# A change to a kernel

A Trainium2 kernel in raw Bass. Each change is traced through the code before it is run; then its result is given, and at the end why.

## The inputs

From the reference program:

~~~python
kernel_name = 'mk_flamingo_gated_d2_seqx_r2_78be30'
~~~

The reference program's inputs, by name, type and shape:

~~~text
x: float32 [8, 100, 512]
ctx_1024: float32 [8, 722, 512]
g_xattn: float32 [2]
g_ffn: float32 [2]
L0_xattn_wq_w: float32 [512, 512]
L0_xattn_wk_w: float32 [512, 512]
L0_xattn_wv_w: float32 [512, 512]
L0_xattn_dense_w: float32 [512, 512]
L0_xattn_wq_b: float32 [512]
L0_xattn_wk_b: float32 [512]
L0_xattn_wv_b: float32 [512]
L0_xattn_dense_b: float32 [512]
L0_ffn_w_gate: float32 [2048, 512]
L0_ffn_w_up: float32 [2048, 512]
L0_ffn_w_down: float32 [512, 2048]
L1_xattn_Wq: float32 [512, 512]
L1_xattn_bq: float32 [512]
L1_xattn_Wk: float32 [512, 512]
L1_xattn_bk: float32 [512]
L1_xattn_Wv: float32 [512, 512]
L1_xattn_bv: float32 [512]
L1_xattn_Wo: float32 [512, 512]
L1_xattn_bo: float32 [512]
L1_xattn_w1: float32 [64, 3]
L1_xattn_b1: float32 [64]
L1_xattn_w2: float32 [64, 64]
L1_xattn_b2: float32 [64]
L1_xattn_w3: float32 [1, 64]
L1_xattn_b3: float32 [1]
L1_ffn_gate_w: float32 [8, 512]
L1_ffn_w_gate: float32 [8, 2048, 512]
L1_ffn_w_up: float32 [8, 2048, 512]
L1_ffn_w_down: float32 [8, 512, 2048]
~~~

## The kernel

This version passes the check below. Parts that the changes do not touch are left out, as marked.

~~~python
from contextlib import ExitStack
import concourse.bass as bass
from concourse import mybir
F32 = mybir.dt.float32
F32R = mybir.dt.float32r
BF16 = mybir.dt.bfloat16
ALU = mybir.AluOpType
ACT = mybir.ActivationFunctionType
AX = mybir.AxisListType.X
P = 128
NB, NQ, D = 8, 100, 512
NK = 722
NH, DH = 16, 32
DC = D // P
HPC = P // DH
KC = (NK + P - 1) // P
# ... lines 17 to 21 left out
BANK = 512
INNER = 2048
NE = 8
CAP = NQ // NE * 2
# ... lines 26 to 30 left out
FREE = 1
# ... lines 32 to 34 left out
def one(ap, i):
    return ap[:, bass.ds(i, 1)]
# ... lines 37 to 40 left out
class Mem:
# ... lines 42 to 48 left out
    def sb(self, name, shape, dt=F32):
        return self.ctx.enter_context(self.nc.sbuf_tensor(f"{self.tag}_{name}", shape, dt))
    def ps(self, name, shape, dt=F32):
        return self.ctx.enter_context(self.nc.psum_tensor(f"{self.tag}_{name}", shape, dt))
# ... lines 53 to 65 left out
        self.before, self.n, self.base = self.n, 0, 0
# ... lines 67 to 70 left out
def setup_stage(nc, S, x, g_xattn, g_ffn, following):
    with ExitStack() as ctx:
# ... lines 73 to 75 left out
        with nc.Block() as block:
            @block.sync
            def _(sp):
                sp.dma_start(gates[:, 0:2], spread(g_xattn, P)).then_inc(x_in, 16)
                sp.dma_start(gates[:, 2:4], spread(g_ffn, P)).then_inc(x_in, 16)
                sp.dma_start(S.X[0:NQ], x.rearrange("b q d -> q b d")).then_inc(x_in, 16)
# ... lines 82 to 84 left out
            def _(pool):
                nc.gpsimd.memset(S.ident[:], 0.0).then_inc(ident_zero, 1)
# ... lines 87 to 91 left out
            def _(dve):
                dve.wait_ge(ident_done, 1)
                nc.vector.tensor_copy(S.identb[:], S.ident[:]).then_inc(gates_done, 1)
            @block.scalar
            def _(act):
                act.wait_ge(x_in, 48)
                nc.scalar.activation(S.tanh_g[:], gates[:], ACT.Tanh).then_inc(gates_done, 1)
def attention_stage(nc, S, layer, ctx_dram, wq, bq, wk, bk, wv, bv, wo, bo, mlp=None, following=()):
    L1 = mlp is not None
    tag = f"at{layer}"
    with ExitStack() as ctx:
        m = Mem(nc, ctx, tag)
        sb, ps, sem = m.sb, m.ps, m.sem
# ... lines 105 to 134 left out
        if L1:
            w1, b1, w2, b2, w3, b3 = mlp
# ... lines 137 to 151 left out
        tb = ps("tb", [P, 2, BANK])
        ob = ps("ob", [P, BANK])
# ... lines 154 to 158 left out
        small_in, ctx_in, dve_own = (sem(n) for n in ("small_in", "ctx_in", "dve_own"))
        var_ready, std_ready, pre_done = (sem(n) for n in ("var_ready", "std_ready", "pre_done"))
# ... lines 161 to 193 left out
        with nc.Block() as block:
            @block.sync
            def _(sp):
# ... lines 197 to 203 left out
                if L1:
# ... lines 205 to 208 left out
                    sp.dma_start(b2_col[:], b2.rearrange("(d a) -> d a", a=1), allow_slow_non_contiguous=True).then_inc(small_in, 16)
# ... lines 210 to 213 left out
                for half in range(2):
                    sp.wait_ge(q_out, DC * (half + 1))
                    for b in range(QB):
                        sp.dma_start(q_dram[half * QB + b].rearrange("p (c q) -> p c q", c=DC), Q_half[half][:, b]).then_inc(q_stored, 16)
                sp.wait_ge(q_stored, 16 * NB)
                def load_queries(b):
                    sp.dma_start(QT[:].rearrange("p c q -> p (c q)"), q_dram[bass.ds(b, 1)].rearrange("a p n -> p (a n)")).then_inc(q_in, 16)
# ... lines 221 to 224 left out
                with sp.Fori(0, NB - 1) as b:
                    sp.wait_ge(front_mm, b * NF + KC)
# ... lines 227 to 232 left out
            def _(pe):
                pe.sem_inc(pT_mm1, FREE)
                pe.sem_inc(pv_mm, FREE)
                pe.sem_inc(xnT_mm, 2 * FREE)
# ... lines 237 to 249 left out
                with pe.Fori(0, NB // 2) as b2:
                    for r in range(2):
                        pe.wait_ge(xn_ready, b2 * 2 + r + 1)
                        pe.wait_ge(xnT_ready, FREE + b2 * 2 + max(r - 1, 0))
# ... lines 254 to 257 left out
                if L1:
                    pe.wait_ge(small_in, 16 * NSMALL)
                    nc.tensor.transpose(mb[0:DM, 0:DM], w2_nat[:], S.ident[0:DM, 0:DM]).then_inc(w2_mm, 1)
                pe.wait_ge(wT_copied, DC)
                pe.wait_ge(xnT_ready, FREE + NB)
                for g in range(QG):
# ... lines 264 to 267 left out
                    half, o = g // DC, g % DC
# ... lines 269 to 276 left out
                def front(b, g, part, first=False):
# ... lines 278 to 289 left out
                    else:
                        if g == KC and part == 0:
                            pe.wait_ge(front_out, b * NF + KC)
                        o, half = (g - KC) // 2, (g - KC) % 2
# ... lines 294 to 299 left out
                def batch(b, final):
                    def next_front(step):
                        if not final:
                            for g, part in FRONT.get(step, ()):
                                front(b + 1, g, part)
# ... lines 305 to 326 left out
                    def transpose_probs(h):
                        pe.wait_ge(exp_done, b * NH + h + 1)
                        for half, mm in enumerate((pT_mm0, pT_mm1)):
                            if h == 0:
                                pe.wait_ge(v_act if half == 0 else v_dve, b * 3 + 3)
                            else:
                                pe.wait_ge(pT_act if half == 0 else pT_dve, FREE + b * NH + h)
# ... lines 334 to 349 left out
                    def transpose_rdenom():
                        pe.wait_ge(rd_ready, b + 1)
                        nc.tensor.transpose(mb[0:NH, 0:NQ], rdenom[0:NQ, :], S.ident[0:NQ, 0:NQ]).then_inc(rdT_mm, 1)
# ... lines 353 to 417 left out
            def _(act):
                act.sem_inc(pT_act, FREE)
                act.sem_inc(xnT_ready, FREE)
                if L1:
                    act.sem_inc(square_act, FREE)
                    act.sem_inc(square_dve, FREE)
                def weights_out(n, wT):
                    for i in range(DC):
                        act.wait_ge(wT_mm, DC * n + i + 1)
                        nc.scalar.copy(wT[:, i, :], wide[:, i, :]).then_inc(wT_copied if n in (0, 3) else whigh_ready, 1)
                weights_out(0, wqT)
                act.wait_ge(var_ready, 1)
                nc.scalar.activation(std[0:NQ, :], std[0:NQ, :], ACT.Sqrt).then_inc(std_ready, 1)
                with act.Fori(0, NB // 2) as b2:
                    for r in range(2):
                        act.wait_ge(xnT_mm, 2 * FREE + b2 * 2 + r + 1)
                        nc.scalar.copy(xnT.rearrange("p c (b r q) -> p b r c q", r=2, q=NQ)[:, bass.ds(b2, 1), r],
                                       tb[:, r, 0:DC * NQ].rearrange("p (a c q) -> p a c q", a=1, c=DC)).then_inc(xnT_ready, 1)
# ... lines 436 to 438 left out
                def front(b, g, first=False):
# ... lines 440 to 446 left out
                    else:
                        o, half = (g - KC) // 2, (g - KC) % 2
                        nc.scalar.activation(KT[:, 0, o, half * KHALF:(half + 1) * KHALF], bank[:, 0:KHALF], ACT.Identity,
                                             bias=bias_k[:, o:o + 1], accum_out=ksum[:, o, half:half + 1]).then_inc(high_done, 1)
                def batch(b, final):
                    def next_front(step):
                        if not final:
                            for g in front_units(step):
                                front(b + 1, g)
                    def values_out(j):
                        act.wait_ge(v_mm, b * KC + j + 1)
                        nc.scalar.copy(V[0:sizes[j], j, :], tb[0:sizes[j], j % 2, :]).then_inc(v_act, 1)
# ... lines 459 to 516 left out
            def _(pool):
# ... lines 518 to 530 left out
                nc.gpsimd.affine_select(out=head_rows[:], in_=head_rows[:], compare_op=ALU.is_ge, fill=0.0, base=0,
                                        pattern=[[1, D]], channel_multiplier=-DH).then_inc(rows_own, 1)
                pool.wait_ge(rows_own, 2)
                nc.gpsimd.affine_select(out=head_rows[:], in_=head_rows[:], compare_op=ALU.is_ge, fill=0.0, base=DH - 1,
                                        pattern=[[-1, D]], channel_multiplier=DH).then_inc(rows_own, 1)
                pool.wait_ge(xn_ready, NB)
                pool.wait_ge(pre_done, 1)
                nc.gpsimd.tensor_tensor(S.X[0:NQ], S.X[0:NQ], bias_o[0:NQ, :].unsqueeze(1).broadcast_to([NQ, NB, D]), ALU.add).then_inc(bias_added, 1)
            @block.vector
            def _(dve):
                dve.sem_inc(pT_dve, FREE)
                dve.sem_inc(x_done, FREE)
# ... lines 543 to 549 left out
                nc.vector.tensor_scalar(std[0:NQ, :], mean_var[0:NQ, :, 1], LN_EPS, None, ALU.add).then_inc(var_ready, 1)
                dve.wait_ge(std_ready, 1)
                link(nc.vector.reciprocal(rstd[0:NQ, :], std[0:NQ, :]))
                with dve.Fori(0, NB // 2) as b2:
                    for r in range(2):
                        b = b2 * 2 + r
                        dve.wait_ge(xnT_mm, b2 * 2 + r + 1)
                        nc.vector.tensor_scalar(xn[0:NQ, r, :].unsqueeze(1), one(S.X[0:NQ], b), one(mean_var[0:NQ], b)[:, :, 0:1].rearrange("p a c -> p (a c)"),
                                                one(rstd[0:NQ], b), ALU.subtract, ALU.mult).then_inc(xn_ready, 1)
# ... lines 559 to 565 left out
                for g in range(QG):
                    half, o = g // DC, g % DC
# ... lines 568 to 570 left out
                    if g == DC:
                        last = nc.vector.tensor_scalar(bias_o[:], bias_o[:], S.tanh_g[:, layer:layer + 1], None, ALU.mult)
# ... lines 573 to 583 left out
                def front(b, g):
                    dve.wait_ge(high_done, b * NF + g + 1)
                    bank = wide[:, g % 4, :]
                    if g < KC:
# ... lines 588 to 590 left out
                    else:
                        o, half = (g - KC) // 2, (g - KC) % 2
                        k = slice(half * KHALF, (half + 1) * KHALF)
                        nc.vector.scalar_tensor_tensor(out=KT[:, 1, o, k], in0=bank[:, 0:KHALF], scalar=bias_k[:, o:o + 1],
                                                       in1=KT[:, 0, o, k].bitcast(F32), op0=ALU.add, op1=ALU.subtract).then_inc(front_out, 1)
                        r = g - KC - 1
# ... lines 597 to 605 left out
                def batch(b, final):
                    def next_front(step):
                        if not final:
                            for g in front_units(step):
                                front(b + 1, g)
                    def values_out(j):
                        dve.wait_ge(v_mm, b * KC + j + 1)
                        nc.vector.tensor_copy(V[0:sizes[j], j, :], tb[0:sizes[j], j % 2, :]).then_inc(v_dve, 1)
                    def probsT_out(h):
                        dve.wait_ge(pT_mm1, FREE + b * NH + h + 1)
                        nc.vector.tensor_scalar(probsT[:, h % 2, HALVES[0]:KC, :], tb[:, 1, 0:HALVES[1] * NQ].rearrange("p (j q) -> p j q", j=HALVES[1]),
# ... lines 617 to 627 left out
                    if not L1:
                        for h in range(NH + LAG + 1):
                            if h == NH + 3:
                                spread_out()
                            if h == 2:
                                for j in range(1, KC, 2):
                                    values_out(j)
                            if h < NH:
                                dve.wait_ge(score_mm, b * NH + h + 1)
                                nc.vector.tensor_reduce(neg_max[0:NQ, h:h + 1].unsqueeze(2), wide[0:NQ, 2 * (h % 2):2 * (h % 2) + 2, 0:KHALF],
# ... lines 638 to 644 left out
                            if h < NH + 3:
                                next_front(h - NH)
                    else:
# ... lines 648 to 651 left out
                        for h in range(NH + 1):
# ... lines 653 to 658 left out
                                dve.wait_ge(score_out, b * NH + h)
                                nc.vector.tensor_scalar(neg_max[0:NQ, h - 1:h], maxs[0:NQ, h - 1:h], -1.0, None, ALU.mult).then_inc(max_ready, 1)
                            if h % 2 == 0 and h >= 2:
                                square(h - 2)
                            if h == 3:
                                link(nc.vector.tensor_reduce(ksum1[:], ksum[:], axis=AX, op=ALU.add))
                                link(nc.vector.tensor_tensor(qk4[:].unsqueeze(1), one(qsum[:], b), ksum1[:].unsqueeze(1), ALU.mult))
# ... lines 666 to 672 stand in the diff
                        link(nc.vector.reciprocal(denom1[0:NQ, :], denom1[0:NQ, :]))
# ... lines 674 to 684 stand in the diff
                        for h in range(NH):
                            if h == NH - 2:
                                invert_denom()
                            probsT_out(h)
                            if h == NH - 1:
                                rdenT_out()
                            next_front(h - 1)
                        spread_out()
                    dve.wait_ge(pv_mm, FREE + b + 1)
                    link(nc.vector.tensor_tensor(OT[:], ob[:, 0:DC * NQ].rearrange("p (c q) -> p c q", c=DC), OT[:], ALU.mult))
                    nc.vector.tensor_tensor(OT[:], OT[:], bias_v[:].unsqueeze(2).broadcast_to([P, DC, NQ]), ALU.add).then_inc(ot_ready, 1)
                    if L1:
                        next_front(NH - 1)
                        next_front(NH)
                    else:
                        next_front(3)
                    dve.wait_ge(y_mm, b + 1)
                    dve.wait_ge(bias_added, 1)
                    xb = one(S.X[0:NQ], b)
                    nc.vector.scalar_tensor_tensor(out=xb, in0=ob[0:NQ, :].unsqueeze(1), scalar=S.tanh_g[0:NQ, layer:layer + 1], in1=xb,
                                                   op0=ALU.mult, op1=ALU.add).then_inc(x_done, 1)
                    if not L1:
                        next_front(4)
# ... lines 708 to 710 left out
                if L1:
                    dve.wait_ge(q_out, QG)
                    for half in range(2):
                        last = nc.vector.tensor_reduce(qsum[:, half * QB:(half + 1) * QB], Q_half[half], axis=AX, op=ALU.add)
# ... lines 715 to 717 left out
                with dve.Fori(0, NB - 1) as b:
# ... lines 719 to 722 left out
class State:
# ... lines 724 to 727 left out
    def place(self, n):
        return self.room[:, n * DC * D:(n + 1) * DC * D].rearrange("p (o i) -> p o i", o=DC)
def square(w):
    return w.rearrange("(o p) i -> p o i", p=P)
def start_state(nc, ctx):
    S = State()
    m = Mem(nc, ctx, "all")
    S.X = m.sb("x", [P, NB, D])
    S.ident = m.sb("ident", [P, P])
    S.identb = m.sb("identb", [P, P], BF16)
    S.ones = m.sb("ones", [P, P])
    S.room = m.sb("room", [P, NH * NK])
    S.room_in = [m.sem(f"room_in{n}") for n in range(3)]
    S.loads = [0, 0, 0]
    S.tanh_g = m.sb("tanh_g", [P, 4])
    return S
def quantised_stage(nc, S, w_gate, w_up, w_down, following):
    with ExitStack() as ctx:
        m = Mem(nc, ctx, "ffn0")
        sb, ps, sem = m.sb, m.ps, m.sem
        RB = INNER // P
        PIECE = 4 * D
        w_f = [S.room[:, 0:RB * D], sb("w_odd", [P, RB * D])]
        w_f.append(w_f[0])
        tern = sb("tern", [P, 2, RB * D], BF16)
        gateT = sb("gateT", [P, DC, INNER], BF16)
        upT = sb("upT", [P, DC, INNER], BF16)
        downT = sb("downT", [P, RB, D], BF16)
# ... lines 756 to 759 left out
        xn, xq = sb("xn", [P, D]), sb("xq", [P, D], BF16)
# ... lines 761 to 763 left out
        sg, hid, hz = sb("sg", [P, 2, BANK]), sb("hid", [P, INNER]), sb("hz", [P, INNER])
# ... lines 765 to 768 left out
        tbank = [ps(f"tbank{i}", [P, 2 * BANK], BF16) for i in range(2)]
        gu = ps("gu", [P, 4, BANK])
        ob = ps("ob", [P, BANK])
        mb = ps("mb", [P, BANK])
        gate_in = list(S.loads)
        w_in = [sem(f"w_in{i}") for i in range(3)]
        (abs_done, part_sum, sum_mm, tern_ready, wT_mm, wT_act, wT_dve, dve_own, var_ready, std_ready) = (sem(n) for n in (
            "abs_done", "part_sum", "sum_mm", "tern_ready", "wT_mm", "wT_act", "wT_dve", "dve_own", "var_ready", "std_ready"))
# ... lines 777 to 785 left out
        with nc.Block() as block:
            @block.sync
            def _(sp):
                sp.dma_start(S.place(3), square(w_gate[3 * D:4 * D])).then_inc(w_in[0], 16)
                sp.dma_start(w_f[1][:].rearrange("p (o i) -> p o i", i=D), w_up.rearrange("(o p) i -> p o i", p=P)).then_inc(w_in[1], 16)
# ... lines 791 to 849 left out
            def _(act):
                act.sem_inc(hqT_out, FREE)
                def weights_out(n, k):
                    act.wait_ge(wT_mm, NT * n + k + 1)
                    nc.scalar.copy(matrix_part(n, k), tbank[k % 2][:]).then_inc(wT_act, 1)
# ... lines 855 to 869 left out
                act.wait_ge(var_ready, 1)
                nc.scalar.activation(std[0:NQ, :], std[0:NQ, :], ACT.Sqrt).then_inc(std_ready, 1)
                def hidden(b):
                    act.wait_ge(xqT_mm, b + 1)
                    nc.scalar.copy(xqT[:], tbank[0][:, 0:DC * P].rearrange("p (c k) -> p c k", c=DC)[:, :, 0:NQ]).then_inc(xqT_ready, 1)
# ... lines 875 to 879 left out
                def down(b):
                    for half in range(2):
                        act.wait_ge(hqT_mm, 2 * b + half + 1)
                        if half == 0:
                            act.wait_ge(y_mm, FREE + b)
                        nc.scalar.copy(hqT[:, 8 * half:8 * half + 8, :], tbank[half][:, 0:8 * NQ].rearrange("p (k q) -> p k q", k=8)).then_inc(hqT_out, 1)
# ... lines 886 to 891 left out
            def _(dve):
                dve.sem_inc(x_done, FREE)
                dve.sem_inc(y_mm, FREE)
                dve.sem_inc(h_part, FREE)
# ... lines 896 to 921 left out
                nc.vector.tensor_scalar(std[0:NQ, :], mean_var[0:NQ, :, 1], LN_EPS, None, ALU.add).then_inc(var_ready, 1)
                dve.wait_ge(std_ready, 1)
# ... lines 924 to 928 left out
                def quantise_rows(b):
                    link(nc.vector.tensor_scalar(xn[0:NQ, :].unsqueeze(1), one(S.X[0:NQ], b),
                                                 one(mean_var[0:NQ], b)[:, :, 0:1].rearrange("p a c -> p (a c)"),
                                                 one(rstd[0:NQ], b), ALU.subtract, ALU.mult))
# ... lines 933 to 937 left out
                def hidden_part(b, n):
                    dve.wait_ge(step_ready, b + 1)
                    dve.wait_ge(silu_done, b * NPC + n + 1)
                    nc.vector.scalar_tensor_tensor(out=hid[0:NQ, n * BANK:(n + 1) * BANK], in0=gu[0:NQ, 2 * (n % 2) + 1, :],
                                                   scalar=gu_step[0:NQ, 1:2], in1=sg[0:NQ, n % 2, :], op0=ALU.mult, op1=ALU.mult).then_inc(h_part, 1)
                def batch(b, left):
# ... lines 944 to 952 left out
                    link(nc.vector.tensor_scalar(y_step[0:NQ, :], h_step[0:NQ, :], w_step[0:NQ, 2:3], S.tanh_g[0:NQ, 2:3], ALU.mult, ALU.mult))
# ... lines 954 to 960 left out
                    xb = one(S.X[0:NQ], b)
                    nc.vector.scalar_tensor_tensor(out=xb, in0=ob[0:NQ, :].unsqueeze(1), scalar=y_step[0:NQ, :], in1=xb,
# ... lines 963 to 970 left out
                with dve.Fori(0, NB - 2) as b:
# ... lines 972 to 976 left out
def mixture_stages(nc, S, gate_w, w_gate, w_up, w_down, out):
    with ExitStack() as ctx:
        m = Mem(nc, ctx, "moe")
        xinT = m.sb("xinT", [P, DC, NE, NB, CAP])
        scatter = m.sb("scatter", [2 * HALF, NB, 2, NQ])
        W = ExpertWeights(m, S, w_gate, w_up, w_down)
        routing_stage(nc, S, gate_w, xinT, scatter, W)
        yT = m.sb("yT", [P, DC, NB, NE, CAP])
        experts_stage(nc, S, W, xinT, yT)
        combine_stage(nc, S, scatter, yT, out)
HALF = NE // 2 * CAP // 2
# ... lines 988 to 991 left out
class ExpertWeights:
    def __init__(self, m, S, w_gate, w_up, w_down):
        self.w_gate, self.w_up, self.w_down = w_gate, w_up, w_down
        size = LOAD * D
        self.places = [S.room[:, n * size:(n + 1) * size] for n in range(NSLOT - 1)] + [m.sb("w_last", [P, size])[:]]
        self.w_in = [m.sem(f"w_in{i}") for i in range(NSLOT)]
    def down_source(self, row):
        return self.w_down.rearrange("e (o p) i -> p (e o) i", p=P)[:, bass.ds(row, 1), :]
    def load(self, sp, e, n, row=None):
        if n < 2 * IB // LOAD:
            w, k = (self.w_gate, self.w_up)[n % 2], LOAD
            src = w[bass.ds(e, 1)].rearrange("a (o p) i -> p (a o) i", p=P)[:, (n // 2) * LOAD:(n // 2 + 1) * LOAD, :]
        else:
            src, k = self.down_source(e * DC + n - 2 * IB // LOAD if row is None else row), 1
        sp.dma_start(self.places[n % NSLOT].rearrange("p (o i) -> p o i", o=k), src).then_inc(self.w_in[n % NSLOT], 16)
def routing_stage(nc, S, gate_w, xinT, scatter, W):
    PAIRS = NB * NE
    with ExitStack() as ctx:
        m = Mem(nc, ctx, "route")
        sb, ps, sem = m.sb, m.ps, m.sem
# ... lines 1012 to 1019 stand in the diff
        affT, work = sb("affT", [PAIRS, NQ]), sb("work", [PAIRS, NQ])
        best = sb("best", [PAIRS, 3, 8])
        maskT = sb("maskT", [PAIRS, NQ])
        mask, rank = sb("mask", [P, PAIRS]), sb("rank", [P, PAIRS])
        upto = sb("upto", [P, NQ])
# ... lines 1025 to 1039 stand in the diff
                sp.dma_start(gw[:], gate_w).then_inc(gw_in, 16)
                for n in range(NSLOT):
                    W.load(sp, 0, n)
            @block.gpsimd
            def _(pool):
                nc.gpsimd.memset(upto[:], 1.0).then_inc(pool_own, 1)
                pool.wait_ge(pool_own, 1)
                nc.gpsimd.affine_select(out=upto[:], in_=upto[:], compare_op=ALU.is_ge, fill=0.0, base=0,
                                        pattern=[[1, NQ]], channel_multiplier=-1).then_inc(pool_own, 1)
                nc.gpsimd.iota(slot[:], [[1, CAP]], base=1, channel_multiplier=0,
# ... lines 1050 to 1070 stand in the diff
                pe.wait_ge(mask_ready, 1)
                nc.tensor.transpose(lb[0:NQ, 0:PAIRS], maskT[:], S.ident[0:PAIRS, 0:PAIRS]).then_inc(mask_mm, 1)
# ... lines 1073 to 1110 stand in the diff
                for b in range(NB):
                    last = nc.vector.bn_aggr(mean_var[0:NQ, b, :], stats[0:NQ, b, :])
                link(last)
# ... lines 1114 to 1128 stand in the diff
                dve.wait_ge(exp_done, 1)
                link(nc.vector.tensor_reduce(total[0:NQ, :], logits[0:NQ], axis=AX, op=ALU.add))
                link(nc.vector.reciprocal(total[0:NQ, :], total[0:NQ, :]))
                nc.vector.tensor_tensor(aff[0:NQ, :].rearrange("p (b e) -> p b e", b=NB), logits[0:NQ],
                                        total[0:NQ, :].unsqueeze(2).broadcast_to([NQ, NB, NE]), ALU.mult).then_inc(aff_ready, 1)
                dve.wait_ge(affT_mm, 1)
                nc.vector.tensor_copy(affT[:], rb[0:PAIRS, 0:NQ])
                link(nc.vector.tensor_copy(work[:], rb[0:PAIRS, 0:NQ]))
                for k in range(CAP // 8):
                    link(nc.vector.max(best[:, k, :], work[:]))
                    link(nc.vector.match_replace(work[:], best[:, k, :], work[:], -1.0))
                nc.vector.tensor_scalar(maskT[:], work[:], 0.0, None, ALU.is_lt).then_inc(mask_ready, 1)
                dve.wait_ge(mask_mm, 1)
                nc.vector.tensor_copy(mask[0:NQ, :], lb[0:NQ, 0:PAIRS]).then_inc(mask_out, 1)
                dve.wait_ge(rank_mm, 1)
                dve.wait_ge(mask_out, 1)
                link(nc.vector.tensor_tensor(rank[0:NQ, :], rb[0:NQ, 0:PAIRS], mask[0:NQ, :], ALU.mult))
                hot = onehot[0:NQ].rearrange("p b (e s) -> p (b e) s", e=NE)
                link(nc.vector.tensor_tensor(hot, rank[0:NQ, :].unsqueeze(2).broadcast_to([NQ, PAIRS, CAP]),
# ... lines 1148 to 1164 stand in the diff
    with ExitStack() as ctx:
        m = Mem(nc, ctx, "exp")
        sb, ps, sem = m.sb, m.ps, m.sem
        w_nat = W.places
        wT = sb("wT", [P, 4, BANK])
        xe = sb("xe", [P, DC, SLOTS])
        sg = sb("sg", [P, 2, SLOTS])
        hT = sb("hT", [P, IB, SLOTS])
        tb = ps("tb", [P, 4, BANK])
        hb = ps("hb", [P, 2, BANK])
        yb = ps("yb", [P, 2, BANK])
# ... lines 1176 to 1183 left out
        with nc.Block() as block:
            @block.sync
            def _(sp):
                with sp.Fori(0, NE - 1) as e:
# ... lines 1188 to 1196 left out
                for n in range(NSLOT, NL):
                    sp.wait_ge(t_mm, (NE - 1) * NGRP + last_group(n - NSLOT) + 1)
                    W.load(sp, NE - 1, n)
            @block.tensor
            def _(pe):
                pe.sem_inc(h_mm, FREE)
                with pe.Fori(0, NE) as e:
                    def transposes(u):
                        for g in (2 * u, 2 * u + 1):
# ... lines 1206 to 1209 left out
                            for t in range(4):
                                if g < 2 * IB:
                                    at = (u % LOAD) * D + t * P
                                else:
                                    at = ((g - 2 * IB) % 4) * 4 * P + t * P
                                last = nc.tensor.transpose(tb[:, g % 4, t * P:(t + 1) * P], w_nat[n % NSLOT][:, at:at + P], S.ident[:])
# ... lines 1216 to 1248 left out
            def weights_out(eng, copy, e, g, done):
                eng.wait_ge(t_mm, e * NGRP + g + 1)
                copy(wT[:, g % 4, :], tb[:, g % 4, :]).then_inc(done, 1)
            @block.scalar
            def _(act):
                act.sem_inc(wT_act, FREE)
                with act.Fori(0, NE) as e:
                    for u in range(NU + 1):
                        if u < NU:
                            weights_out(act, nc.scalar.copy, e, 2 * u, wT_act)
# ... lines 1259 to 1264 left out
            def _(dve):
                dve.sem_inc(wT_dve, FREE)
                dve.sem_inc(h_ready, FREE)
                dve.sem_inc(y_out, FREE)
                def take_tokens(e):
                    nc.vector.tensor_copy(xe[:].rearrange("p c (a n) -> p c a n", a=1),
                                          xinT[:, :, bass.ds(e, 1)].rearrange("p c a b s -> p c a (b s)")).then_inc(xe_ready, 1)
                with dve.Fori(0, NE) as e:
                    dve.wait_ge(h_mm, FREE + e * IB)
                    take_tokens(e)
                    for u in range(NU + 1):
# ... lines 1276 to 1281 left out
                        if u > IB and (u - IB) % 2 == 0:
                            d = (u - IB) // 2 - 1
                            dve.wait_ge(y_mm, e * DC + d + 1)
                            nc.vector.tensor_copy(yT[:, d, :, bass.ds(e, 1), :],
                                                  yb[:, d % 2, 0:SLOTS].rearrange("p (b a s) -> p b a s", b=NB, a=1)).then_inc(y_out, 1)
def combine_stage(nc, S, scatter, yT, out):
    with ExitStack() as ctx:
        m = Mem(nc, ctx, "comb")
        sb, ps, sem = m.sb, m.ps, m.sem
        K = 2 * HALF
        y_b = sb("y_b", [P, DC, 2 * K])
        scat_b = sb("scat_b", [K, 2, NQ])
        y_nat = sb("y_nat", [K, 2, D])
        res = sb("res", [P, 2, D])
        tb = ps("tb", [P, 2, BANK])
        ob = ps("ob", [P, BANK])
        batch_ready, yT_mm, y_act, y_dve, o_mm, res_ready = (sem(n) for n in ("batch_ready", "yT_mm", "y_act", "y_dve", "o_mm", "res_ready"))
        out_done = [sem("out_done0"), sem("out_done1")]
        with nc.Block() as block:
            @block.vector
            def _(dve):
                dve.sem_inc(res_ready, FREE)
                with dve.Fori(0, NB // 2) as b2:
                    for r in range(2):
                        b = b2 * 2 + r
                        nc.vector.tensor_copy(y_b[:].rearrange("p c (a n) -> p c a n", a=1),
                                              yT[:, :, bass.ds(b, 1)].rearrange("p c a e s -> p c a (e s)"))
                        nc.vector.tensor_copy(scat_b[:].unsqueeze(1), one(scatter[:], b)).then_inc(batch_ready, 1)
                        dve.wait_ge(yT_mm, b2 * 4 + 2 * r + 2)
                        nc.vector.tensor_copy(y_nat[:, 1, :], tb[0:K, 1, :]).then_inc(y_dve, 1)
                        dve.wait_ge(o_mm, b2 * 2 + r + 1)
                        dve.wait_ge(out_done[r], 16 * FREE + b2 * 16)
                        nc.vector.scalar_tensor_tensor(out=res[0:NQ, r, :].unsqueeze(1), in0=ob[0:NQ, :].unsqueeze(1), scalar=S.tanh_g[0:NQ, 3:4],
                                                       in1=one(S.X[0:NQ], b), op0=ALU.mult, op1=ALU.add).then_inc(res_ready, 1)
            @block.scalar
            def _(act):
                act.sem_inc(out_done[0], 16 * FREE)
                act.sem_inc(out_done[1], 16 * FREE)
                with act.Fori(0, NB // 2) as b2:
                    for r in range(2):
                        act.wait_ge(yT_mm, b2 * 4 + 2 * r + 1)
                        nc.scalar.copy(y_nat[:, 0, :], tb[0:K, 0, :]).then_inc(y_act, 1)
                        act.wait_ge(res_ready, FREE + b2 * 2 + r + 1)
                        act.dma_start(out[bass.ds(b2 * 2 + r, 1)].rearrange("a q d -> q (a d)"), res[0:NQ, r, :]).then_inc(out_done[r], 16)
                act.wait_ge(out_done[0], 16 * FREE + 16 * (NB // 2))
                act.wait_ge(out_done[1], 16 * FREE + 16 * (NB // 2))
            @block.tensor
            def _(pe):
                with pe.Fori(0, NB) as b:
                    pe.wait_ge(batch_ready, b + 1)
                    for h in range(2):
                        for c in range(DC):
                            last = nc.tensor.transpose(tb[0:K, h, c * P:(c + 1) * P], y_b[:, c, h * K:(h + 1) * K], S.ident[:])
                        last.then_inc(yT_mm, 1)
                    pe.wait_ge(y_act, b + 1)
                    pe.wait_ge(res_ready, FREE + b)
                    nc.tensor.matmul(ob[0:NQ, :], scat_b[:, 0, :], y_nat[:, 0, :], start=True, stop=False)
                    pe.wait_ge(y_dve, b + 1)
                    nc.tensor.matmul(ob[0:NQ, :], scat_b[:, 1, :], y_nat[:, 1, :], start=False, stop=True).then_inc(o_mm, 1)
def flamingo(nc, x, ctx_1024, g_xattn, g_ffn, a0, f0, a1, mlp, f1, out):
    with ExitStack() as ctx:
        S = start_state(nc, ctx)
        weights = lambda a: [square(w) for w in (a[0], a[2], a[4])]
        setup_stage(nc, S, x, g_xattn, g_ffn, weights(a0))
        attention_stage(nc, S, 0, ctx_1024, *a0, following=[square(f0[0][n * D:(n + 1) * D]) for n in range(3)])
        quantised_stage(nc, S, *f0, weights(a1))
        attention_stage(nc, S, 1, ctx_1024, *a1, mlp=mlp)
        mixture_stages(nc, S, *f1, out)
_A0 = ["L0_xattn_" + n for n in ("wq_w", "wq_b", "wk_w", "wk_b", "wv_w", "wv_b", "dense_w", "dense_b")]
_F0 = ["L0_ffn_" + n for n in ("w_gate", "w_up", "w_down")]
_A1 = ["L1_xattn_" + n for n in ("Wq", "bq", "Wk", "bk", "Wv", "bv", "Wo", "bo")]
_MLP = ["L1_xattn_" + n for n in ("w1", "b1", "w2", "b2", "w3", "b3")]
_F1 = ["L1_ffn_" + n for n in ("gate_w", "w_gate", "w_up", "w_down")]
def kernel(**inputs):
# ... lines 1356 to 1365 left out
    out = nc.dram_tensor("out_0_dram", (NB, NQ, D), F32, kind="ExternalOutput").ap()
# ... lines 1367 to 1369 left out
~~~

## The check

Each version is built for the chip and then run in the instruction-level simulator with its race detector on. The run must end, and the outputs must be finite and agree with the reference within bounds. A version can fail by a data race, a semaphore race, a deadlock, NaN or inf, wrong values, a read of memory that it has not written, or a refusal by the build. The simulator fills memory that was never written with NaN and refuses most reads of bytes that still belong to an earlier tile.

## Change 1, to the kernel above

~~~diff
--- before.py
+++ after.py
@@ -666,7 +666,7 @@
                                 link(nc.vector.tensor_tensor(qk_heads[:], qk4[:].unsqueeze(2).broadcast_to([P, DC, HPC]),
                                                              group[:].unsqueeze(1).broadcast_to([P, DC, HPC]), ALU.mult))
                             for j in V_AFTER.get(h, ()):
-                                if j % 2 == 1:
+                                if j % 2 == 1 and h < NH:
                                     values_out(j)
                         dve.wait_ge(square_act, FREE + (b + 1) * (NH // 2))
                         dve.wait_ge(square_dve, FREE + (b + 1) * (NH // 2))
@@ -674,11 +674,12 @@
                         link(nc.vector.tensor_tensor(sqsum[0:NQ, :], sqsum[0:NQ, :], denom1[0:NQ, :], ALU.mult))
                         link(nc.vector.tensor_tensor(sqsum[0:NQ, :], sqsum[0:NQ, :], denom1[0:NQ, :], ALU.mult))
                         nc.vector.tensor_scalar(varr[0:NQ, :], sqsum[0:NQ, :], -1.0 / NK, 1.0 / (NK - 1), ALU.add, ALU.mult).then_inc(stat_ready, 1)
+                        values_out(KC - 1)
                         next_front(-3)
-                        next_front(-2)
                         dve.wait_ge(t_mm, b + 1)
                         link(nc.vector.tensor_scalar(log_t[0:NQ, :], mb[0:NQ, 0:NH], b3_all[0:NQ, :], LOG_T_MIN, ALU.add, ALU.max))
                         nc.vector.tensor_scalar(log_t[0:NQ, :], log_t[0:NQ, :], LOG_T_MAX, None, ALU.min).then_inc(clip_ready, 1)
+                        next_front(-2)
                         dve.wait_ge(inv_ready, b + 1)
                         link(nc.vector.tensor_scalar(ratio[0:NQ, :], inv_t[0:NQ, :], 0.5 * float(DH) ** 0.5, None, ALU.mult))
                         nc.vector.tensor_tensor(bias2[0:NQ, :], neg_max[0:NQ, :], ratio[0:NQ, :], ALU.mult).then_inc(ratio_ready, 1)
@@ -1012,8 +1013,8 @@
         gw, gwT = sb("gw", [NE, D]), sb("gwT", [P, DC, NE])
         stats, mean_var = sb("stats", [P, NB, 6]), sb("mean_var", [P, NB, 2])
         std, rstd = sb("std", [P, NB]), sb("rstd", [P, NB])
-        xs = sb("xs", [P, D])
-        xT = sb("xT", [P, DC, NQ])
+        xs = sb("xs", [P, 2, D])
+        xT = sb("xT", [P, 2, DC, NQ])
         logits = sb("logits", [P, NB, NE])
         top, total = sb("top", [P, NB]), sb("total", [P, NB])
         aff = sb("aff", [P, PAIRS])
@@ -1025,15 +1026,17 @@
         slot = sb("slot", [P, CAP])
         onehot = sb("onehot", [P, NB, NE * CAP])
         gated = sb("gated", [P, NB, NE * CAP])
-        hot_b, gated_b = sb("hot_b", [P, NE * CAP]), sb("gated_b", [P, NE * CAP])
-        tb, lb, rb, gb = (ps(n, [P, BANK]) for n in ("tb", "lb", "rb", "gb"))
-        xb_ps = ps("xb_ps", [P, 2, BANK])
+        hot_b, gated_b = sb("hot_b", [P, 2, NE * CAP]), sb("gated_b", [P, 2, NE * CAP])
+        tb = ps("tb", [P, 2, BANK])
+        lb, rb, gb = (ps(n, [P, BANK]) for n in ("lb", "rb", "gb"))
+        xb_ps = [ps("xb_ps", [P, 2, BANK]), tb]
+        GB = BANK // 2
         (gw_in, gwT_mm, gwT_ready, xs_ready, xT_mm, xT_ready, logit_mm, logit_out, sub_done, exp_done, aff_ready, affT_mm,
-         mask_ready, mask_mm, mask_out, rank_mm, hot_ready, batch_ready, gather_mm, gather_out, gatedT_mm, gatedT_out, dve_own,
+         mask_ready, mask_mm, mask_out, rank_mm, hot_ready, batch_ready, gather_mm, gather_dve, gather_act, gatedT_mm, gatedT_out, dve_own,
          pool_own, var_ready, std_ready) = (sem(n) for n in (
              "gw_in", "gwT_mm", "gwT_ready", "xs_ready", "xT_mm", "xT_ready", "logit_mm", "logit_out", "sub_done", "exp_done",
              "aff_ready", "affT_mm", "mask_ready", "mask_mm", "mask_out", "rank_mm", "hot_ready", "batch_ready", "gather_mm",
-             "gather_out", "gatedT_mm", "gatedT_out", "dve_own", "pool_own", "var_ready", "std_ready"))
+             "gather_dve", "gather_act", "gatedT_mm", "gatedT_out", "dve_own", "pool_own", "var_ready", "std_ready"))
         with nc.Block() as block:
             @block.sync
             def _(sp):
@@ -1050,21 +1053,23 @@
                                allow_small_or_imprecise_dtypes=True).then_inc(pool_own, 1)
             @block.tensor
             def _(pe):
-                pe.sem_inc(gatedT_mm, FREE)
+                pe.sem_inc(gatedT_mm, 2 * FREE)
                 pe.wait_ge(gw_in, 16)
                 for c in range(DC):
-                    last = nc.tensor.transpose(tb[:, c * NE:(c + 1) * NE], gw[:, c * P:(c + 1) * P], S.ident[0:NE, 0:NE])
+                    last = nc.tensor.transpose(rb[:, c * NE:(c + 1) * NE], gw[:, c * P:(c + 1) * P], S.ident[0:NE, 0:NE])
                 last.then_inc(gwT_mm, 1)
                 pe.wait_ge(gwT_ready, 1)
-                with pe.Fori(0, NB) as b:
-                    pe.wait_ge(xs_ready, b + 1)
-                    for c in range(DC):
-                        last = nc.tensor.transpose(tb[:, c * NQ:(c + 1) * NQ], xs[0:NQ, c * P:(c + 1) * P], S.ident[0:NQ, 0:NQ])
-                    last.then_inc(xT_mm, 1)
-                    pe.wait_ge(xT_ready, b + 1)
-                    pe.wait_ge(logit_out, FREE + b)
-                    for c in range(DC):
-                        last = nc.tensor.matmul(lb[0:NQ, 0:NE], xT[:, c, :], gwT[:, c, :], start=(c == 0), stop=(c == DC - 1))
+                with pe.Fori(0, NB // 2) as b2:
+                    for r in range(2):
+                        pe.wait_ge(xs_ready, b2 * 2 + r + 1)
+                        for c in range(DC):
+                            last = nc.tensor.transpose(tb[:, r, c * NQ:(c + 1) * NQ], xs[0:NQ, r, c * P:(c + 1) * P], S.ident[0:NQ, 0:NQ])
+                        last.then_inc(xT_mm, 1)
+                    pe.wait_ge(logit_out, FREE + b2)
+                    for r in range(2):
+                        pe.wait_ge(xT_ready, b2 * 2 + r + 1)
+                        for c in range(DC):
+                            last = nc.tensor.matmul(lb[0:NQ, r * NE:(r + 1) * NE], xT[:, r, c, :], gwT[:, c, :], start=(c == 0), stop=(c == DC - 1))
                     last.then_inc(logit_mm, 1)
                 pe.wait_ge(aff_ready, 1)
                 nc.tensor.transpose(rb[0:PAIRS, 0:NQ], aff[0:NQ, :], S.ident[0:NQ, 0:NQ]).then_inc(affT_mm, 1)
@@ -1073,38 +1078,52 @@
                 pe.wait_ge(mask_out, 1)
                 pe.wait_ge(pool_own, 3)
                 nc.tensor.matmul(rb[0:NQ, 0:PAIRS], upto[0:NQ, :], mask[0:NQ, :], start=True, stop=True).then_inc(rank_mm, 1)
-                with pe.Fori(0, NB) as b:
-                    pe.wait_ge(batch_ready, b + 1)
-                    pe.wait_ge(gather_out, FREE + b)
-                    for c in range(DC):
-                        last = nc.tensor.matmul(xb_ps[:, c // 2, (c % 2) * NE * CAP:(c % 2 + 1) * NE * CAP], xs[0:NQ, c * P:(c + 1) * P],
-                                                hot_b[0:NQ, :], start=True, stop=True)
-                    last.then_inc(gather_mm, 1)
-                    pe.wait_ge(gatedT_out, FREE + b)
-                    for h in range(2):
-                        last = nc.tensor.transpose(gb[0:2 * HALF, h * NQ:(h + 1) * NQ], gated_b[0:NQ, h * 2 * HALF:(h + 1) * 2 * HALF],
-                                                   S.ident[0:NQ, 0:NQ])
-                    last.then_inc(gatedT_mm, 1)
+                with pe.Fori(0, NB // 2) as b2:
+                    for r in range(2):
+                        b = b2 * 2 + r
+                        pe.wait_ge(batch_ready, b + 1)
+                        pe.wait_ge(gather_dve, b + 1)
+                        pe.wait_ge(gather_act, b + 1)
+                        for c in range(DC):
+                            last = nc.tensor.matmul(xb_ps[r][:, c // 2, (c % 2) * NE * CAP:(c % 2 + 1) * NE * CAP], xs[0:NQ, r, c * P:(c + 1) * P],
+                                                    hot_b[0:NQ, r, :], start=True, stop=True)
+                        last.then_inc(gather_mm, 1)
+                        pe.wait_ge(gatedT_out, b + 1)
+                        for h in range(2):
+                            last = nc.tensor.transpose(gb[0:2 * HALF, r * GB + h * NQ:r * GB + (h + 1) * NQ],
+                                                       gated_b[0:NQ, r, h * 2 * HALF:(h + 1) * 2 * HALF], S.ident[0:NQ, 0:NQ])
+                        last.then_inc(gatedT_mm, 1)
+            def gather_half(copy, b, r, half):
+                for c in (2 * half, 2 * half + 1):
+                    last = copy(xinT[:, c, :, bass.ds(b, 1), :],
+                                xb_ps[r][:, half, (c % 2) * NE * CAP:(c % 2 + 1) * NE * CAP].rearrange("p (e a s) -> p e a s", e=NE, a=1))
+                return last
             @block.scalar
             def _(act):
-                act.sem_inc(gatedT_out, FREE)
+                act.sem_inc(gatedT_out, 2 * FREE)
+                act.sem_inc(gather_act, 2 * FREE)
                 act.wait_ge(var_ready, 1)
                 nc.scalar.activation(std[0:NQ, :], std[0:NQ, :], ACT.Sqrt).then_inc(std_ready, 1)
-                with act.Fori(0, NB) as b:
-                    act.wait_ge(xT_mm, b + 1)
-                    nc.scalar.copy(xT[:], tb[:, 0:DC * NQ].rearrange("p (c q) -> p c q", c=DC)).then_inc(xT_ready, 1)
+                with act.Fori(0, NB // 2) as b2:
+                    for r in range(2):
+                        act.wait_ge(xT_mm, b2 * 2 + r + 1)
+                        nc.scalar.copy(xT[:, r], tb[:, r, 0:DC * NQ].rearrange("p (c q) -> p c q", c=DC)).then_inc(xT_ready, 1)
                 act.wait_ge(sub_done, 1)
                 nc.scalar.activation(logits[0:NQ], logits[0:NQ], ACT.Exp).then_inc(exp_done, 1)
-                with act.Fori(0, NB) as b:
-                    act.wait_ge(gatedT_mm, FREE + b + 1)
-                    nc.scalar.copy(one(scatter[:], b), gb[0:2 * HALF, 0:2 * NQ].rearrange("p (a h q) -> p a h q", a=1, h=2)).then_inc(gatedT_out, 1)
+                with act.Fori(0, NB // 2) as b2:
+                    for r in range(2):
+                        b = b2 * 2 + r
+                        act.wait_ge(gather_mm, b + 1)
+                        gather_half(nc.scalar.copy, b, r, 1).then_inc(gather_act, 1)
+                        act.wait_ge(gatedT_mm, 2 * FREE + b + 1)
+                        nc.scalar.copy(one(scatter[:], b), gb[0:2 * HALF, r * GB:r * GB + 2 * NQ].rearrange("p (a h q) -> p a h q", a=1, h=2)).then_inc(gatedT_out, 1)
             @block.vector
             def _(dve):
                 dve.sem_inc(logit_out, FREE)
-                dve.sem_inc(gather_out, FREE)
+                dve.sem_inc(gather_dve, 2 * FREE)
                 link = Chain(dve, dve_own)
                 dve.wait_ge(gwT_mm, 1)
-                nc.vector.tensor_copy(gwT[:], tb[:, 0:DC * NE].rearrange("p (c e) -> p c e", c=DC)).then_inc(gwT_ready, 1)
+                nc.vector.tensor_copy(gwT[:], rb[:, 0:DC * NE].rearrange("p (c e) -> p c e", c=DC)).then_inc(gwT_ready, 1)
                 for b in range(NB):
                     last = nc.vector.bn_stats(stats[0:NQ, b, :], S.X[0:NQ, b, :])
                 link(last)
@@ -1114,15 +1133,16 @@
                 nc.vector.tensor_scalar(std[0:NQ, :], mean_var[0:NQ, :, 1], LN_EPS, None, ALU.add).then_inc(var_ready, 1)
                 dve.wait_ge(std_ready, 1)
                 link(nc.vector.reciprocal(rstd[0:NQ, :], std[0:NQ, :]))
-                def normalise(b):
-                    return nc.vector.tensor_scalar(xs[0:NQ, :].unsqueeze(1), one(S.X[0:NQ], b),
+                def normalise(b, r):
+                    return nc.vector.tensor_scalar(xs[0:NQ, r, :].unsqueeze(1), one(S.X[0:NQ], b),
                                                    one(mean_var[0:NQ], b)[:, :, 0:1].rearrange("p a c -> p (a c)"),
                                                    one(rstd[0:NQ], b), ALU.subtract, ALU.mult)
-                with dve.Fori(0, NB) as b:
-                    normalise(b).then_inc(xs_ready, 1)
-                    dve.wait_ge(logit_mm, b + 1)
-                    nc.vector.tensor_copy(one(logits[0:NQ], b), lb[0:NQ, 0:NE].unsqueeze(1)).then_inc(logit_out, 1)
-                dve.wait_ge(logit_out, FREE + NB)
+                with dve.Fori(0, NB // 2) as b2:
+                    for r in range(2):
+                        normalise(b2 * 2 + r, r).then_inc(xs_ready, 1)
+                    dve.wait_ge(logit_mm, b2 + 1)
+                    nc.vector.tensor_copy(logits[0:NQ, bass.ds(b2 * 2, 2), :], lb[0:NQ, 0:2 * NE].rearrange("p (r e) -> p r e", r=2)).then_inc(logit_out, 1)
+                dve.wait_ge(logit_out, FREE + NB // 2)
                 link(nc.vector.tensor_reduce(top[0:NQ, :], logits[0:NQ], axis=AX, op=ALU.max))
                 nc.vector.tensor_tensor(logits[0:NQ], logits[0:NQ], top[0:NQ, :].unsqueeze(2).broadcast_to([NQ, NB, NE]),
                                         ALU.subtract).then_inc(sub_done, 1)
@@ -1148,17 +1168,17 @@
                                              slot[0:NQ, :].unsqueeze(1).broadcast_to([NQ, PAIRS, CAP]), ALU.is_equal))
                 link(nc.vector.tensor_tensor(gated[0:NQ].rearrange("p b (e s) -> p (b e) s", e=NE), hot,
                                              aff[0:NQ, :].unsqueeze(2).broadcast_to([NQ, PAIRS, CAP]), ALU.mult))
-                with dve.Fori(0, NB) as b:
-                    dve.wait_ge(gatedT_mm, FREE + b)
-                    normalise(b)
-                    nc.vector.tensor_copy(hot_b[0:NQ, :].unsqueeze(1), one(onehot[0:NQ], b))
-                    nc.vector.tensor_copy(gated_b[0:NQ, :].unsqueeze(1), one(gated[0:NQ], b)).then_inc(batch_ready, 1)
-                    dve.wait_ge(gather_mm, b + 1)
-                    for c in range(DC):
-                        last = nc.vector.tensor_copy(xinT[:, c, :, bass.ds(b, 1), :],
-                                                     xb_ps[:, c // 2, (c % 2) * NE * CAP:(c % 2 + 1) * NE * CAP].rearrange(
-                                                         "p (e a s) -> p e a s", e=NE, a=1))
-                    last.then_inc(gather_out, 1)
+                with dve.Fori(0, NB // 2) as b2:
+                    for r in range(2):
+                        b = b2 * 2 + r
+                        dve.wait_ge(gatedT_mm, b + 1)
+                        normalise(b, r)
+                        nc.vector.tensor_copy(hot_b[0:NQ, r, :].unsqueeze(1), one(onehot[0:NQ], b))
+                        nc.vector.tensor_copy(gated_b[0:NQ, r, :].unsqueeze(1), one(gated[0:NQ], b)).then_inc(batch_ready, 1)
+                    for r in range(2):
+                        b = b2 * 2 + r
+                        dve.wait_ge(gather_mm, b + 1)
+                        gather_half(nc.vector.tensor_copy, b, r, 0).then_inc(gather_dve, 1)
 def experts_stage(nc, S, W, xinT, yT):
     NU = IB + IB // 2
     NGRP = 2 * NU
~~~

### Trace

1. The diff, hunk by hunk.
 - Attention, L1 vector batch: `values_out(j)` gains `and h < NH`; `values_out(KC - 1)` is added after `stat_ready`; `next_front(-2)` moves below `clip_ready`. Touches `V`, `tb` bank 1, `v_dve`, `wide`, `mb`, `front_out`.
 - Routing SBUF: `xs`, `xT`, `hot_b`, `gated_b` gain an axis of 2.
 - Routing PSUM: `tb` becomes two banks; `xb_ps` is a list of a two-bank tensor and `tb`; `GB = BANK // 2`; `gather_out` splits into `gather_dve` and `gather_act`.
 - PE: gw transposes go to `rb`; the logit and gather loops run in pairs.
 - ACT: paired `xT` copies, half of the gather, `scatter` copies from `gb` at `r * GB`.
 - DVE: paired normalise and logits, half of the gather.

2. Attention, `values_out(KC - 1)`. KC = (722+127)//128 = 6, so j = 5, odd, bank `tb[:, 1]`. The wait is `v_mm >= b*6 + 6` and the increment is `v_dve`. Is the count per batch still 3, as `transpose_probs(0)` needs with `b * 3 + 3`? That holds if `V_AFTER` puts only j = 5 at h = NH among the odd ones; the table is left out. Could the later position block the chain? Before it DVE waits on `square_act` and `square_dve`, after which it increments `stat_ready`. The only printed PE wait on `v_dve` is at `transpose_probs(0)`, needing exp results that come after `ratio_ready`. No printed cycle.

3. Attention, `next_front(-2)` after `t_mm`. Is there a loop in which PE needs `front_out` of a step -2 unit before it issues the matmul that increments `t_mm`? The one printed wait of that kind is `if g == KC and part == 0: pe.wait_ge(front_out, b * NF + KC)`. Which step holds g = KC is in the left-out `FRONT`, and PE's place for it is left out as well. The printed lines show no cycle.

4. PSUM space in routing: `tb` 2 banks, `lb`, `rb`, `gb` 3, `xb_ps` 2, total 7 of 8. SBUF grows by 2048 + 1600 + 768 + 768 bytes per partition, about 5 KiB, and the total cannot be formed from the printed lines.

5. The gw transposes. PE writes `rb[:, 0:32]`, then `gwT_mm`; DVE copies `rb` into `gwT` with `gwT_ready`; PE waits for it. The next write of `rb` is the aff transpose after `aff_ready`, far later on DVE. The bytes read are the bytes written.

6. The logit loop, b2 = 0. DVE writes `xs[:, 0]`, `xs[:, 1]`, `xs_ready` 1, 2. PE transposes into `tb` bank 0 and bank 1, `xT_mm` 1, 2. ACT reads bank 0 while PE may write bank 1: different banks. PE waits `logit_out >= 1`, met by the seed, then `xT_ready` 1 and 2, and writes `lb[0:100, 0:8]` and `8:16`. The second group's `start=True` clears bits of the bank only, and the first group is already finished; the Trainium skill's PSUM page says the data stays. DVE waits `logit_mm >= 1` and reads 16 columns as [100, 2, 8] into `logits[0:NQ, bass.ds(b2 * 2, 2), :]`. Shapes agree.

7. A middle trip, b2 = 1. DVE rewrites `xs` after `logit_mm >= 1`, so both transposes are done. PE rewrites `tb[:, 0]` having waited `xT_ready >= 2` in trip 0. ACT rewrites `xT[:, 0]` after `xT_mm >= 3`; that transpose follows trip 0's matmuls and, per the TensorE page, matmuls complete in program order. PE writes `lb` after `logit_out >= 2`. Last trip b2 = 3 leaves `logit_out` at 5, which `FREE + NB // 2` = 5 asks for.

8. Gather, PE, b = 0 and 1. NE*CAP = 192, so columns reach 384 in each bank. `xb_ps[1]` is `tb`: its last readers were ACT's `xT` copies, all waited through `xT_ready >= 8`. Seeds: `gather_dve` 2, `gather_act` 2; b = 2 needs 3 from each, that is both halves of b = 0 copied. DVE reads half 0 (bank 0 of each pair), ACT half 1 (bank 1), so the two readers never meet in one bank.

9. DVE staging. b = 0 and b = 1 need `gatedT_mm` 1 and 2, met by the seed of 2. b = 2 needs 3, which is b = 0's transposes; these follow b = 0's matmuls on PE, so `xs[:, 0]`, `hot_b[:, 0]`, `gated_b[:, 0]` are free. b = 7 needs 8, the transposes of b = 5. For progress: PE at b = 2 needs `gather_dve >= 3`, issued by DVE in trip 0 before it waits for anything of b = 2. No deadlock.

10. The `gb` buffer. PE writes
 `gb[0:2 * HALF, r * GB + h * NQ:r * GB + (h + 1) * NQ]` after `pe.wait_ge(gatedT_out, b + 1)`; ACT reads `gb[0:2 * HALF, r * GB:r * GB + 2 * NQ]` after `gatedT_mm >= 2 + b + 1`.
 2*HALF = 96, so partitions 0 to 95. `gb` is `[P, BANK]`, one bank of 512 fp32. r = 0 covers columns 0 to 199, r = 1 columns 256 to 455. The bytes are disjoint; the bank and quadrants 0 to 2 are the same. Does anything order ACT's read for b = 0 against PE's write for b = 1?

11. Values for step 10. `gatedT_out` is seeded with 2. PE at b = 1 waits for 2 and passes on the seed alone, whether or not ACT's b = 0 `scatter` copy has run. The other PE waits at b = 1 are `batch_ready >= 2` (DVE alone, itself on seeded `gatedT_mm >= 2`), `gather_dve >= 2` and `gather_act >= 2`, both met by seeds. No path leads from ACT's copy of b = 0 to PE's transposes of b = 1. At b = 2 PE waits 3, which is b = 0's copy; ACT's copy of b = 1 may then be reading while PE writes columns 0 to 199. So the pair is unordered at every step but across two batches.

12. Is that a fault? The PSUM page says that a TensorE write with a ScalarE read on one bank and quadrant at the same time raises `PSUM_COLLISION`, disjoint columns included, and that guards must go by bank and quadrant, not address. Could timing separate them? ACT first copies two gather pieces of 192 columns, then `scatter`; PE runs two transposes, four matmuls, two transposes. The intervals are of similar length and nothing fixes them, so ordering is by chance. The old code had PE wait for `FREE + b`, the copy of the previous batch, and was strictly alternating; the seed of 2 removed that.

13. Remaining places. `xinT` is written by ACT for c = 2, 3 and by DVE for c = 0, 1, disjoint. `scatter` is written by ACT only. Engine operands are legal: ACT and DVE read PSUM in fp32, PE writes it. In routing each semaphore is incremented by one engine after its seed, and the seeds come from that same engine, as `act.sem_inc(gatedT_out, 2 * FREE)` shows.

14. Weighing. Values, counts and progress in routing hold. The attention reorder rests partly on left-out tables, without a printed fault. The one fault met is the double use of the single `gb` bank by PE and ACT without an order between consecutive batches. The forecast is a bank conflict between a PE transpose into `gb` and ACT's `scatter` copy, reported as a race; the doubt is whether the detector reports disjoint columns when the schedule happens to keep them apart.

Verdict before the run: it fails with a data race (chance of passing: 32 in 100).

### Result

The version failed with a data race.

~~~text
PsumBankConflict: PSUM bank conflict (core 0): Activation READ(route_gb) and the earlier PE WRITE(route_gb) both use PSUM bank 4, partitions 0-31, and nothing orders them: the earlier instruction is PE instruction #8943 and engine Activation is only synchronized with PE instructions through #8937.
Prior Instruction I-6288 :  PE Matmult out=[dt.float32@route_gb_set+356:[[512, 96], [1, 100]]] in=[dt.float32@all_ident_set:[[128, 100], [1, 100]], dt.float32@route_gated_b_set+288:[[384, 100], [1, 96]]] start_tensor_calc=True stop_tensor_calc=True is_transpose=True tile_size=(128, 128) tile_position=(0, 0)  update:S[route_gatedT_mm]++1
Current Instruction I-6345 : ACT TensorCopy out=[dt.float32@moe_scatter_set:R[Activation_tmp_6350][[1600, 96], [1, 200]]] in=[dt.float32@route_gb_set:[[512, 96], [1, 200]]]  update:S[route_gatedT_out]++1
~~~

## Trying a fix

Steps 10 to 12 found this. Offset 356 is `GB + NQ`, so PE #8943 is b = 1's second transpose; I-6345 reads from column 0, b = 0's copy. `gatedT_out` seeded 2 leaves them unordered in bank 4. Two slots in flight need one bank each.

~~~diff
--- before.py
+++ after.py
@@ -1029,7 +1029,8 @@
         hot_b, gated_b = sb("hot_b", [P, 2, NE * CAP]), sb("gated_b", [P, 2, NE * CAP])
         tb = ps("tb", [P, 2, BANK])
-        lb, rb, gb = (ps(n, [P, BANK]) for n in ("lb", "rb", "gb"))
+        lb, rb = (ps(n, [P, BANK]) for n in ("lb", "rb"))
+        gb = ps("gb", [P, 2 * BANK])
         xb_ps = [ps("xb_ps", [P, 2, BANK]), tb]
-        GB = BANK // 2
+        GB = BANK
         (gw_in, gwT_mm, gwT_ready, xs_ready, xT_mm, xT_ready, logit_mm, logit_out, sub_done, exp_done, aff_ready, affT_mm,
          mask_ready, mask_mm, mask_out, rank_mm, hot_ready, batch_ready, gather_mm, gather_dve, gather_act, gatedT_mm, gatedT_out, dve_own,
~~~

With `GB = BANK`, r = 0 and r = 1 use separate banks, and b = 2 waits for `gatedT_out >= 3`, b = 0's copy, before reusing the first. PSUM in routing becomes 2 + 1 + 1 + 2 + 2 = 8 banks, an exact fit; no outer PSUM tensor is printed. The gather reads already keep to separate banks. Left-out lines and a fault hidden behind the first stop remain small risks. Chance of passing: 91 in 100.

The patched version passed the check.

The pass confirms that one bank per slot closes the reported conflict, and that routing's eight banks are accepted by the build; the patched version was not run on a chip. It cures the fault: PE and ACT keep their two-deep overlap, and only reuse of a bank waits for its earlier copy. The price is the last free PSUM bank in routing. Another place to mend it is the seed `2 * FREE` of `gatedT_out`, at the cost of that overlap.

## Why change 1 failed

The deciding rule goes by bank and quadrant, not by address: disjoint columns of one bank still conflict. The Trainium skill's PSUM page states it, and the check applies it.

Before the change the lines were protected by a seed of 1 with the wait `FREE + b`, which held PE until ACT had copied the previous batch out of `gb`.

By that page a chip is harmed too: an overlap raises `PSUM_COLLISION` and corrupts reads (not run).

The trace in hindsight. Steps 10 and 11 decided it, and they hold. Step 12's "similar length" is a guess about timing, but the fault does not need it. Steps 2 and 3 rested on the left-out `V_AFTER` and `FRONT`; the patched version keeps that reorder unchanged and passed the check, so no fault was found in it. Step 4's open SBUF total is settled by the failing run itself: the version was built and reached the race detector. The doubt in step 14 about disjoint columns is settled: they were reported as a bank conflict.

To carry over. When a PSUM buffer is double-buffered by column offset and its semaphore seed is raised to 2, check whether both halves lie in one bank and share a quadrant; if they do, the waits must still order the two engines' accesses to that bank and quadrant, across the halves too.
